# A change to a kernel

A Trainium2 kernel in Tile. Each change is traced through the code before it is run; then its result is given, and at the end why.

## The inputs

The reference program's inputs, by name, type and shape:

~~~text
x: float32 [1, 128, 256]
ctx_768: float32 [1, 12544, 192]
L0_xattn_Wq: float32 [256, 256]
L0_xattn_bq: float32 [256]
L0_xattn_Wk: float32 [192, 256]
L0_xattn_bk: float32 [256]
L0_xattn_Wv: float32 [192, 256]
L0_xattn_bv: float32 [256]
L0_xattn_W1: float32 [256, 512]
L0_xattn_b1: float32 [512]
L0_xattn_W2: float32 [512, 256]
L0_xattn_b2: float32 [256]
L0_attn_c_attn_w: float32 [256, 768]
L0_attn_c_attn_b: float32 [768]
L0_attn_c_proj_w: float32 [256, 256]
L0_attn_c_proj_b: float32 [256]
L0_ffn_Wg: float32 [256, 8]
L0_ffn_bg: float32 [8]
L0_ffn_W1: float32 [8, 256, 1024]
L0_ffn_b1: float32 [8, 1024]
L0_ffn_W2: float32 [8, 1024, 256]
L0_ffn_b2: float32 [8, 256]
L1_xattn_Wq: float32 [256, 1024]
L1_xattn_Wk: float32 [192, 1024]
L1_xattn_Wv: float32 [192, 1024]
L1_xattn_Wo: float32 [1024, 256]
L1_xattn_bo: float32 [256]
L1_attn_W: float32 [256, 256]
L1_ffn_router_kernel_DE: float32 [256, 8]
L1_ffn_kernel_gating_EDF: float32 [8, 256, 512]
L1_ffn_kernel_up_EDF: float32 [8, 256, 512]
L1_ffn_kernel_down_EFD: float32 [8, 512, 256]
~~~

## The kernel

This version passes the check below. Parts that the changes do not touch are left out, as marked.

~~~python
# ... lines 1 to 4 stand in the diff
from concourse.masks import make_identity
from concourse._compat import with_exitstack
F32 = mybir.dt.float32
AF = mybir.ActivationFunctionType
ALU = mybir.AluOpType
AX = mybir.AxisListType
P = 128
D = 256
C = 192
SK = 12544
# ... lines 15 to 20 stand in the diff
COL_BQ, COL_BK, COL_XB1, COL_AQK, COL_B1 = 0, 2, 4, 8, 12
COLS = 76
@with_exitstack
# ... lines 24 to 40 stand in the diff
        k, n = ap.shape
        t = pool.tile([P, k // P, n], F32, tag=tag or name, name=name)
        nc.sync.dma_start(t, ap.rearrange("(c p) n -> p c n", p=P))
        return t
    def context_weight(pool, name, ap):
        n = ap.shape[1]
        lo = pool.tile([P, n], F32, tag=name + "_lo", name=name + "_lo")
        hi = pool.tile([P, n], F32, tag=name + "_hi", name=name + "_hi")
        nc.sync.dma_start(lo, ap[0:P, :])
        nc.sync.dma_start(hi[0:64, :], ap[P:C, :])
        nc.sync.dma_start(hi[64:P, :], ap[P:C, :])
        return lo, hi
    ident = const.tile([P, P], F32, name="ident")
    make_identity(nc, ident)
    ones = const.tile([P, P], F32, name="ones")
    nc.gpsimd.memset(ones, 1.0)
    headmask = const.tile([P, 8], F32, name="headmask")
    nc.gpsimd.memset(headmask, 1.0)
    nc.gpsimd.affine_select(
        out=headmask, in_=headmask, compare_op=ALU.is_ge, fill=0.0, base=0,
        pattern=[[-16, 8]], channel_multiplier=1,
    )
    nc.gpsimd.affine_select(
# ... lines 64 to 69 stand in the diff
        out=causal, in_=causal, compare_op=ALU.is_ge, fill=-1e10, base=0,
        pattern=[[-1, P]], channel_multiplier=1,
    )
    rank = const.tile([P, NE], F32, name="rank")
    for e in range(NE):
        nc.gpsimd.memset(rank[:, e : e + 1], float(NE - e))
    eps = const.tile([P, 1], F32, name="eps")
    nc.gpsimd.memset(eps, EPS)
    rows = const.tile([1, ROWS], F32, name="rows")
    cols = const.tile([P, COLS], F32, name="cols")
    nc.sync.dma_start(cols, a["cols"])
    nc.sync.dma_start(rows, a["rows"])
    def add_row(ps, off, n, start=False, rows=rows):
        nc.tensor.matmul(ps, ones[0:1, :], rows[0:1, off : off + n], start=start, stop=True)
# ... lines 84 to 95 left out
    def transposed(pool, t, n, name, tag):
        tT = pool.tile([P, n, P], F32, tag=tag, name=name)
        for g in range(0, n, 4):
            m = min(4, n - g)
            pt = ps_t(f"{name}_ps{g}")
            for i in range(m):
                nc.tensor.transpose(pt[:, i * P : (i + 1) * P], t[:, (g + i) * P : (g + i + 1) * P], ident)
            nc.vector.tensor_copy(tT[:, g : g + m, :].rearrange("p c n -> p (c n)"), pt[:, : m * P])
        return tT
# ... lines 105 to 108 left out
    def block_diagonal(pool, qT, chunk, qbd):
        nc.vector.tensor_tensor(
            qbd[:, 8 * chunk : 8 * chunk + 8, :],
            qT.unsqueeze(1).to_broadcast([P, 8, P]),
            headmask.unsqueeze(2).to_broadcast([P, 8, P]),
            ALU.mult,
        )
    def normalised(pool, acc, hd, name):
        rden = small.tile([P, NH], F32, tag="rden", name=name + "_rden")
        nc.vector.reciprocal(rden, acc[:, :, hd])
        o = pool.tile([P, NH, hd], F32, tag="o", name=name)
        nc.vector.tensor_tensor(
# ... lines 121 to 257 stand in the diff
        pr = small.tile([P, NE], F32, tag="r_e", name=name + "_e")
        nc.scalar.activation(pr, logits, AF.Exp, bias=nmax)
        tot = small.tile([P, 1], F32, tag="r_tot", name=name + "_tot")
        nc.vector.tensor_reduce(tot, pr, AX.X, ALU.add)
        rtot = small.tile([P, 1], F32, tag="r_rtot", name=name + "_rtot")
        nc.vector.reciprocal(rtot, tot)
        prob = small.tile([P, NE], F32, tag="r_p", name=name + "_p")
        nc.vector.tensor_scalar(prob, pr, rtot, None, ALU.mult)
        best = []
        for i in range(2):
# ... lines 268 to 271 left out
            first = small.tile([P, 1], F32, tag=f"r_first{i}", name=f"{name}_first{i}")
# ... lines 273 to 280 left out
        return best
    def combined(best, ws, scale, name):
        w = small.tile([P, NE], F32, tag="r_w", name=name + "_w")
        nc.vector.tensor_scalar(w, best[0][1], ws[0], None, ALU.mult)
        w2 = small.tile([P, NE], F32, tag="r_w2", name=name + "_w2")
        nc.vector.scalar_tensor_tensor(w2, best[1][1], ws[1], w, ALU.mult, ALU.add)
        w3 = small.tile([P, NE], F32, tag="r_w3", name=name + "_w3")
# ... lines 288 to 308 stand in the diff
                    nc.tensor.matmul(
                        pq[:, :P], xwq[:, c, j * P : (j + 1) * P], xnT[:, c, :], start=(c == 0), stop=(c == 1)
                    )
                qT = work.tile([P, P], F32, tag="qT", name=f"x0_qT{j}", bufs=2)
# ... lines 313 to 323 stand in the diff
                for c in range(2):
                    nc.tensor.matmul(
# ... lines 326 to 332 stand in the diff
                    ALU.add, ALU.max,
                )
            py = ps_mm("x0_py")
            for f in range(4):
# ... lines 337 to 342 stand in the diff
            kT = work.tile([P, 2, P], F32, name="a0_kT")
            for j in range(4):
# ... lines 345 to 351 stand in the diff
                    qT = work.tile([P, P], F32, tag="qT", name=f"a0_qT{j}", bufs=2)
                    nc.vector.tensor_scalar(qT, pq[:, :P], b, 0.25, ALU.add, ALU.mult)
                    block_diagonal(work, qT, j, qbd)
                else:
# ... lines 356 to 362 stand in the diff
            nc.vector.tensor_copy(v[:, :, 0:16], pv[:, :D].rearrange("p (h d) -> p h d", d=16))
            acc = work.tile([P, NH, 17], F32, name="a0_acc")
            for g in range(2):
                st = ps_wide(f"a0_s{g}").rearrange("p a (b n) -> p (a b) n", n=P)
                for e in range(8):
                    nc.tensor.matmul(st[:, e, :], qbd[:, 8 * g + e, :], kT[:, g, :], start=True, stop=True)
                sm = work.tile([P, 8, P], F32, tag="sm", name=f"a0_sm{g}", bufs=2)
# ... lines 370 to 376 left out
                pT = transposed(work, p.rearrange("p e n -> p (e n)"), 8, f"a0_pT{g}", tag="apT")
                av = ps_mm(f"a0_av{g}")
# ... lines 379 to 384 left out
                )
            o = normalised(work, acc, 16, "a0_o")
            oT = transposed(work, o, 2, "a0_oT", tag="oT")
            py = ps_mm("a0_py")
            for c in range(2):
                nc.tensor.matmul(py[:, :D], oT[:, c, :], cpw[:, c, :], start=(c == 0), stop=False)
            add_row(py[:, :D], ROW_PROJ, D)
# ... lines 392 to 400 stand in the diff
            nc.tensor.matmul(pl[:, :NE], xnT[:, c, :], wg[:, c, :], start=(c == 0), stop=False)
        add_row(pl[:, :NE], ROW_BG, NE)
        best = router(pl[:, :NE], "f0")
        den = small.tile([P, 1], F32, tag="den", name="f0_den")
        nc.vector.tensor_scalar(den, best[0][0], best[1][0], 1e-6, ALU.add, ALU.add)
        rden = small.tile([P, 1], F32, tag="rden1", name="f0_rden")
# ... lines 407 to 419 stand in the diff
            nc.vector.tensor_tensor(hb, st, b1.unsqueeze(2).to_broadcast([P, 8, P]), ALU.add)
            hT = work.tile([P, 8, P], F32, tag="hT", name=f"f0_hT{e}")
# ... lines 422 to 440 stand in the diff
            for i in range(4):
# ... lines 442 to 462 stand in the diff
        xn, xnT = layernorm(x, "ln4")
        pc = ps_mm("a1_pc")
        for c in range(2):
            nc.tensor.matmul(pc[:, :D], ones, awT[:, c, :], start=(c == 0), stop=(c == 1))
        wsum = work.tile([P, D], F32, name="a1_wsum")
        nc.scalar.copy(wsum, pc[:, :D])
        ps = ps_mm("a1_ps")
# ... lines 470 to 485 left out
        vs = small.tile([P, 1], F32, tag="s_vs", name="a1_vs")
# ... lines 487 to 493 left out
        rs = small.tile([P, 1], F32, tag="s_rs", name="a1_rs")
# ... lines 495 to 506 left out
    with tc.tile_pool(name="l1f", bufs=2) as work:
        _, xnT = layernorm(x, "ln5")
# ... lines 509 to 513 left out
        nc.vector.tensor_tensor(dif, best[1][0], best[0][0], ALU.subtract)
        e2 = small.tile([P, 1], F32, tag="e2", name="f1_e2")
        nc.scalar.activation(e2, dif, AF.Exp)
        den = small.tile([P, 1], F32, tag="den", name="f1_den")
        nc.vector.tensor_scalar(den, e2, 1.0, None, ALU.add)
        rden = small.tile([P, 1], F32, tag="rden1", name="f1_rden")
# ... lines 520 to 536 stand in the diff
            fuse = work.tile([P, 4, P], F32, tag="fuse", name=f"f1_fuse{e}")
            nc.vector.tensor_tensor(fuse.rearrange("p f n -> p (f n)"), st[:, 1, :], act, ALU.mult)
            py = ps_mm(f"f1_py{e}")
            for f in range(4):
                nc.tensor.matmul(py[:, :D], fuse[:, f, :], wd[:, f, :], start=(f == 0), stop=(f == 3))
            y = xp.tile([P, D], F32, tag="x", name=f"x6_{e}")
# ... lines 543 to 587 left out
~~~

## The check

Each version is built for the chip and then run in the instruction-level simulator with its race detector on. The run must end, and the outputs must be finite and agree with the reference within bounds. A version can fail by a data race, a semaphore race, a deadlock, NaN or inf, wrong values, a read of memory that it has not written, or a refusal by the build. The simulator fills memory that was never written with NaN and refuses most reads of bytes that still belong to an earlier tile. Tile gives a tile its slot at its first write; tiles of one tag take their slots in the order in which the code first writes them, while other ready work may be reordered; a deadlock over slots is found when the kernel is built. The race detector takes semaphore waits and drains, with what follows from them, as order. Queue order serves between TensorE's matmuls and transposes, except in the row-tile case below; on another engine it does not order a compute instruction's write after an earlier compute instruction's read, whatever the distance. It also counts as data races, when nothing orders them, two engines on one PSUM bank and 32-partition quadrant, reads included; two matmuls from different row tiles of one tiling mode into one bank and quadrant; and two Pool instructions in which different Q7 cores both read or both write the same 16 partitions, the cores being counted from each operand's start partition. A wait on an engine's compute instruction covers its earlier compute instructions. Most reads of SBUF or PSUM bytes last written under another tensor's name are refused, padding included.

## Change 1, to the kernel above

~~~diff
--- before.py
+++ after.py
@@ -1,4 +1,4 @@
-from contextlib import ExitStack
+from contextlib import ExitStack, contextmanager
 import concourse.bass as bass
 import concourse.tile as tile
 from concourse import mybir
@@ -15,6 +15,8 @@
 NH = 16
 NE = 8
 KB = 512
+SB = 1024
+RING = 27
 EPS = 1e-5
 ROW_BV, ROW_XB2, ROW_AV, ROW_PROJ, ROW_BO, ROW_BG = 0, 256, 512, 768, 1024, 1280
 ROWS = 1288
@@ -24,17 +26,27 @@
 def perceiver(ctx: ExitStack, tc: tile.TileContext, a: dict, out: bass.AP):
     nc = tc.nc
     const = ctx.enter_context(tc.tile_pool(name="const", bufs=1))
-    ctxp = ctx.enter_context(tc.tile_pool(name="ctxp", bufs=1))
-    ffnw = ctx.enter_context(tc.tile_pool(name="ffnw", bufs=2))
+    ring = ctx.enter_context(tc.tile_pool(name="ring", bufs=RING))
     xp = ctx.enter_context(tc.tile_pool(name="xp", bufs=2))
     small = ctx.enter_context(tc.tile_pool(name="small", bufs=4))
-    psum = ctx.enter_context(tc.tile_pool(name="psum", bufs=2, space=bass.MemoryType.PSUM))
-    def ps_wide(name):
-        return psum.tile([P, 2, KB], F32, tag="wide", name=name)
-    def ps_t(name):
-        return psum.tile([P, KB], F32, tag="t", name=name)
-    def ps_mm(name):
-        return psum.tile([P, KB], F32, tag="mm", name=name)
+    banks = {}
+    @contextmanager
+    def psum_pool(name, w):
+        with tc.tile_pool(name=name, bufs=2, space=bass.MemoryType.PSUM) as pool:
+            banks["pool"], banks["w"] = pool, w
+            yield pool
+    def ps_s(name):
+        return banks["pool"].tile([P, 2, KB], F32, tag="s", name=name)
+    def ps_w(name):
+        return banks["pool"].tile([P, KB], F32, tag="w", name=name, bufs=banks["w"])
+    def slot(name):
+        return ring.tile([P, 2 * KB], F32, tag="p", name=name)
+    def slot_weight(name, ap):
+        k, n = ap.shape
+        t = slot(name)[:, : (k // P) * n].rearrange("p (c n) -> p c n", n=n)
+        nc.sync.dma_start(t, ap.rearrange("(c p) n -> p c n", p=P))
+        return t
+    ps_wide, ps_t, ps_mm = ps_s, ps_w, ps_w
     x = xp.tile([P, D], F32, tag="x", name="x0")
     nc.sync.dma_start(x, a["x"][0])
     def weight(pool, name, ap, tag=None):
@@ -64,6 +76,11 @@
         out=headmask, in_=headmask, compare_op=ALU.is_ge, fill=0.0, base=15,
         pattern=[[16, 8]], channel_multiplier=-1,
     )
+    parity = const.tile([P, 2], F32, name="parity")
+    for u in range(2):
+        nc.vector.tensor_reduce(
+            parity[:, u : u + 1], headmask.rearrange("p (i u) -> p u i", u=2)[:, u, :], AX.X, ALU.add
+        )
     causal = const.tile([P, P], F32, name="causal")
     nc.gpsimd.memset(causal, 0.0)
     nc.gpsimd.affine_select(
@@ -121,137 +138,67 @@
             o, acc[:, :, 0:hd], rden.unsqueeze(2).to_broadcast([P, NH, hd]), ALU.mult
         )
         return o.rearrange("p h d -> p (h d)")
-    NB = (SK + KB - 1) // KB
-    ctx_lo, ctx_hi = [], []
-    def load_context():
-        for i in range((NB + 1) // 2):
-            k0 = i * 2 * KB
-            w = min(2 * KB, SK - k0)
-            lo = ctxp.tile([P, w], F32, tag=f"ctx_lo{i}", name=f"ctx_lo{i}")
-            hi = ctxp.tile([P, min(KB, w)], F32, tag=f"ctx_hi{i}", name=f"ctx_hi{i}")
-            nc.sync.dma_start(lo, a["ctxT"][0:P, k0 : k0 + w])
-            for s in range(0, w, KB):
-                n = min(KB, w - s)
-                r = 64 * (s // KB)
-                nc.sync.dma_start(hi[r : r + 64, :n], a["ctxT"][P:C, k0 + s : k0 + s + n])
-            ctx_lo.append(lo)
-            ctx_hi.append(hi)
-    def cross_attention(work, name, hd, head_q, wk, wv, bk=None, bv=None):
-        hpc = P // hd
-        ppc = hpc // 2
-        npair = NH // 2
-        acc = work.tile([P, NH, hd + 1], F32, tag="acc", name=name + "_acc", bufs=1)
-        negmax = [
-            work.tile([P, NH], F32, tag=f"negmax{i}", name=f"{name}_negmax{i}", bufs=1) for i in range(2)
-        ]
-        steps = [(b, p) for b in range(NB) for p in range(npair)]
-        kvs, scores = {}, {}
-        def project(t):
-            b, pair = steps[t]
-            if pair % ppc:
-                return
-            j = pair // ppc
-            n = min(KB, SK - b * KB)
-            nk = n // P
-            lo = ctx_lo[b // 2][:, (b % 2) * KB : (b % 2) * KB + n]
-            r = 64 * (b % 2)
-            hi = ctx_hi[b // 2][r : r + 64, :n]
-            js = slice(j * P, (j + 1) * P)
-            pk = ps_mm(f"{name}_pk{b}_{j}")
-            nc.tensor.matmul(pk[:, :n], wk[0][:, js], lo, start=True, stop=False)
-            nc.tensor.matmul(pk[:, :n], wk[1][r : r + 64, js], hi, start=False, stop=True)
-            kT = work.tile([P, KB], F32, tag="kT", name=f"{name}_kT{b}_{j}", bufs=3)
-            if bk is None:
-                nc.scalar.copy(kT[:, :n], pk[:, :n])
-            else:
-                nc.scalar.activation(kT[:, :n], pk[:, :n], AF.Identity, bias=cols[:, bk + j : bk + j + 1])
-            pv = ps_mm(f"{name}_pv{b}_{j}")
-            for kc in range(nk):
+    NS = (SK + SB - 1) // SB
+    def load_context(pool, name, s, bufs):
+        k0 = s * SB
+        n = min(SB, SK - k0)
+        h = n // 2
+        lo = pool.tile([P, SB], F32, tag="ctx_lo", name=name + "_lo", bufs=bufs)
+        hi = pool.tile([P, SB // 2], F32, tag="ctx_hi", name=name + "_hi", bufs=bufs)
+        nc.sync.dma_start(lo[:, :n], a["ctxT"][0:P, k0 : k0 + n])
+        for r in range(2):
+            nc.sync.dma_start(
+                hi[64 * r : 64 * r + 64, :h], a["ctxT"][P:C, k0 + r * h : k0 + (r + 1) * h]
+            )
+        return lo, hi, h
+    def project_keys(name, wk, cx, j):
+        lo, hi, h = cx
+        ps = [ps_w(f"{name}_{r}") for r in range(2)]
+        js = slice(j * P, (j + 1) * P)
+        def tiled():
+            for r in range(2):
+                rs = slice(64 * r, 64 * r + 64)
+                nc.tensor.matmul(ps[r][:, :h], wk[1][rs, js], hi[rs, :h], start=True, stop=False)
+        def whole(r):
+            nc.tensor.matmul(ps[r][:, :h], wk[0][:, js], lo[:, r * h : (r + 1) * h], start=False, stop=True)
+        return ps, tiled, whole
+    def project_values(name, wv, cx, j):
+        lo, hi, h = cx
+        ps = [ps_w(f"{name}_{r}") for r in range(2)]
+        js = slice(j * P, (j + 1) * P)
+        def tiled():
+            for kc in range(h // P):
                 ks = slice(kc * P, (kc + 1) * P)
-                nc.tensor.matmul(pv[:, ks], lo[:, ks], wv[0][:, js], start=True, stop=False)
-                nc.tensor.matmul(pv[:, ks], hi[:, ks], wv[1][r : r + 64, js], start=False, stop=True)
-            v = work.tile([P, 4, hpc, hd + 1], F32, tag="v", name=f"{name}_v{b}_{j}", bufs=3)
-            nc.gpsimd.memset(v[:, :, :, hd : hd + 1], 1.0)
-            src = pv[:, :n].rearrange("p (k h d) -> p k h d", h=hpc, d=hd)
-            if bv is None:
-                nc.vector.tensor_copy(v[:, :nk, :, 0:hd], src)
-            else:
-                for kc in range(nk):
-                    nc.vector.tensor_tensor(
-                        v[:, kc, :, 0:hd], src[:, kc],
-                        bv[:, js].rearrange("p (h d) -> p h d", d=hd), ALU.add,
-                    )
-            kvs[b, j] = (kT, v)
-        def score(t):
-            b, pair = steps[t]
-            n = min(KB, SK - b * KB)
-            kT, _ = kvs[b, pair // ppc]
-            st = ps_wide(f"{name}_s{b}_{pair}")
-            for u in range(2):
-                q, r0, r1 = head_q(2 * pair + u)
-                nc.tensor.matmul(st[:, u, :n], q, kT[r0:r1, :n], start=True, stop=True)
-            scores[t] = st
-        def attend(t):
-            b, pair = steps[t]
-            n = min(KB, SK - b * KB)
-            nk = n // P
-            st = scores.pop(t)
-            _, v = kvs[b, pair // ppc]
-            hs = slice(2 * pair, 2 * pair + 2)
-            now, old = negmax[b % 2], negmax[1 - b % 2]
-            if b == 0:
-                nc.vector.tensor_reduce(now[:, hs], st[:, :, :n], AX.X, ALU.max, negate=True)
-            else:
-                mine = small.tile([P, 2], F32, tag="mine", name=f"{name}_mine{t}")
-                nc.vector.tensor_reduce(mine, st[:, :, :n], AX.X, ALU.max, negate=True)
-                nc.vector.tensor_tensor(now[:, hs], mine, old[:, hs], ALU.min)
-                fall = small.tile([P, 2], F32, tag="fall", name=f"{name}_fall{t}")
-                nc.vector.tensor_tensor(fall, now[:, hs], old[:, hs], ALU.subtract)
-                keep = small.tile([P, 2], F32, tag="keep", name=f"{name}_keep{t}")
-                nc.scalar.activation(keep, fall, AF.Exp)
-            p = work.tile([P, 2, KB], F32, tag="p", name=f"{name}_p{t}", bufs=2)
-            for u in range(2):
-                h = 2 * pair + u
-                nc.scalar.activation(p[:, u, :n], st[:, u, :n], AF.Exp, bias=now[:, h : h + 1])
-            av = ps_mm(f"{name}_av{t}")
-            for u in range(2):
-                pt = ps_t(f"{name}_pt{t}_{u}")
-                for kc in range(nk):
-                    ks = slice(kc * P, (kc + 1) * P)
-                    nc.tensor.transpose(pt[:, ks], p[:, u, ks], ident)
-                pT = work.tile([P, KB], F32, tag="pT", name=f"{name}_pT{t}_{u}", bufs=3)
-                if u == 0:
-                    nc.vector.tensor_copy(pT[:, :n], pt[:, :n])
-                else:
-                    nc.scalar.copy(pT[:, :n], pt[:, :n])
-                e = (2 * pair + u) % hpc
-                for kc in range(nk):
+                for r in range(2):
+                    rs = slice(64 * r, 64 * r + 64)
                     nc.tensor.matmul(
-                        av[:, u * (hd + 1) : (u + 1) * (hd + 1)],
-                        pT[:, kc * P : (kc + 1) * P], v[:, kc, e, :],
-                        start=(kc == 0), stop=(kc == nk - 1),
-                    )
-            if b == 0:
-                nc.vector.tensor_copy(
-                    acc[:, hs, :].rearrange("p h d -> p (h d)"), av[:, : 2 * (hd + 1)]
+                        ps[r][:, ks], hi[rs, ks], wv[1][rs, js], start=(kc == 0), stop=False,
+                        skip_group_check=True,
+                    )
+        def whole(r):
+            for kc in range(h // P):
+                nc.tensor.matmul(
+                    ps[r][:, kc * P : (kc + 1) * P], lo[:, r * h + kc * P : r * h + (kc + 1) * P],
+                    wv[0][:, js], start=False, stop=True, skip_group_check=True,
                 )
-            else:
-                for u in range(2):
-                    h = 2 * pair + u
-                    nc.vector.scalar_tensor_tensor(
-                        acc[:, h, :], acc[:, h, :], keep[:, u : u + 1],
-                        av[:, u * (hd + 1) : (u + 1) * (hd + 1)], ALU.mult, ALU.add,
-                    )
-        project(0)
-        project(1)
-        score(0)
-        for t in range(len(steps)):
-            if t + 2 < len(steps):
-                project(t + 2)
-            if t + 1 < len(steps):
-                score(t + 1)
-            attend(t)
-        return acc
+        return ps, tiled, whole
+    def turned(name, src):
+        pt = ps_w(name)
+        m = src.shape[1]
+        for i in range(m):
+            nc.tensor.transpose(pt[:, i * P : (i + 1) * P], src[:, i, :], ident)
+        return pt[:, : m * P].rearrange("p (m q) -> p m q", q=P)
+    def diagonal(dst, negm):
+        _, m, n, _ = dst.shape
+        nc.vector.tensor_tensor(
+            dst, ident.unsqueeze(1).unsqueeze(1).to_broadcast([P, m, n, P]),
+            negm.rearrange("p (a u) -> p a u", a=m).unsqueeze(3).to_broadcast([P, m, n, P]), ALU.mult,
+        )
+    def evacuated(i, dst, src):
+        if i:
+            nc.scalar.copy(dst, src)
+        else:
+            nc.vector.tensor_copy(dst, src)
     def router(logits, name):
         nmax = small.tile([P, 1], F32, tag="r_nmax", name=name + "_nmax")
         nc.vector.tensor_reduce(nmax, logits, AX.X, ALU.max, negate=True)
@@ -288,21 +235,35 @@
         nc.vector.tensor_scalar(w3, w2, scale, None, ALU.mult)
         return w3
     with tc.tile_pool(name="l0w", bufs=1) as lw:
-        xwq = weight(lw, "xwq", a["L0_xattn_Wq"])
+        xwq = slot_weight("xwq", a["L0_xattn_Wq"])
         xwk = context_weight(lw, "xwk", a["L0_xattn_Wk"])
         xwv = context_weight(lw, "xwv", a["L0_xattn_Wv"])
-        load_context()
-        xw1 = weight(lw, "xw1", a["L0_xattn_W1"])
-        xw2 = weight(lw, "xw2", a["L0_xattn_W2"])
-        caw = weight(lw, "caw", a["L0_attn_c_attn_w"])
-        cpw = weight(lw, "cpw", a["L0_attn_c_proj_w"])
-        with tc.tile_pool(name="l0x", bufs=1) as work:
+        with psum_pool("ps0", 3) as pp, tc.tile_pool(name="l0x", bufs=1) as work:
+            AHEAD, LAG = 4, 13
+            NV = 6
+            sbs = [(j, s) for j in range(2) for s in range(NS)]
+            groups = [(m, g) for m, (j, s) in enumerate(sbs) for g in range(min(SB, SK - s * SB) // 256)]
+            per_octet = len(groups) // 2
+            first = [t % per_octet % 10 == 0 for t in range(len(groups))]
+            last = [t + 1 == len(groups) or first[t + 1] for t in range(len(groups))]
+            range_of, start_of = [], []
+            for t in range(len(groups)):
+                if first[t]:
+                    start_of.append(t)
+                range_of.append(len(start_of) - 1)
+            kTs, ps, mx, spreads, os, deferred = {}, {}, {}, {}, {}, {}
+            vs = [work.tile([P, 8, 152], F32, name=f"x0_v{i}") for i in range(NV)]
+            for v in vs:
+                nc.gpsimd.memset(v, 1.0)
+            acc = [work.tile([P, 2, 4, 17], F32, name=f"x0_acc{j}") for j in range(2)]
+            negmax = [[work.tile([P, 8], F32, name=f"x0_negmax{j}_{i}") for i in range(2)] for j in range(2)]
+            ctxs = {}
             _, xnT = layernorm(x, "ln0")
             pb = ps_mm("bvb_ps")
             add_row(pb[:, :D], ROW_BV, D, start=True)
             bvb = work.tile([P, D], F32, name="bvb")
             nc.vector.tensor_copy(bvb, pb[:, :D])
-            qbd = work.tile([P, NH, P], F32, tag="qbd", name="x0_qbd")
+            qz = work.tile([P, 2, 2, P], F32, name="x0_qz")
             for j in range(2):
                 pq = ps_mm(f"x0_pq{j}")
                 for c in range(2):
@@ -313,11 +274,204 @@
                 nc.vector.tensor_scalar(
                     qT, pq[:, :P], cols[:, COL_BQ + j : COL_BQ + j + 1], 0.25, ALU.add, ALU.mult
                 )
-                block_diagonal(work, qT, j, qbd)
-            acc = cross_attention(
-                work, "x0", 16, lambda h: (qbd[:, h, :], 0, P), xwk, xwv, bk=COL_BK, bv=bvb
-            )
-            o = normalised(work, acc, 16, "x0_o")
+                for u in range(2):
+                    nc.vector.tensor_scalar(qz[:, j, u, :], qT, parity[:, u : u + 1], None, ALU.mult)
+            def pieces(t):
+                if t >= len(groups):
+                    return [], [], []
+                m, g = groups[t]
+                j, s = sbs[m]
+                if g == 0:
+                    ctxs[m] = load_context(work, f"x0_ctx{m}", s, 2)
+                    kTs[m] = work.tile([P, SB], F32, tag="kT", name=f"x0_kT{m}", bufs=3)
+                lo, hi, h = ctxs[m]
+                v = vs[m % NV]
+                bias = cols[:, COL_BK + j : COL_BK + j + 1]
+                tiled, whole, out = [], [], []
+                def keys_out(r, src):
+                    nc.vector.tensor_scalar(kTs[m][:, r * h : (r + 1) * h], src[:, :h], bias, None, ALU.add)
+                def values_out(r, src):
+                    n = h // P
+                    nc.vector.tensor_copy(
+                        v[:, r * n : (r + 1) * n, 0:136].rearrange("p k (h d) -> p k h d", d=17)[:, :, :, 0:16],
+                        src[:, :h].rearrange("p (k h d) -> p k h d", h=8, d=16),
+                    )
+                def first_half(kind, make, w, evacuate):
+                    unit = make(f"x0_{kind}{m}", w, ctxs[m], j)
+                    tiled.append(unit[1])
+                    whole.append(lambda: unit[2](0))
+                    out.append(lambda: evacuate(0, unit[0][0]))
+                    deferred[m, kind] = lambda: unit[2](1), lambda: evacuate(1, unit[0][1])
+                def second_half(kind):
+                    wh, ev = deferred.pop((m, kind))
+                    whole.append(wh)
+                    out.append(ev)
+                short = s == NS - 1
+                if g == 0:
+                    first_half("k", project_keys, xwk, keys_out)
+                if g == 1 or short:
+                    second_half("k")
+                if g == 2 or short:
+                    first_half("v", project_values, xwv, values_out)
+                if g == 3 or short:
+                    second_half("v")
+                return tiled, whole, out
+            def scores(t):
+                m, g = groups[t]
+                st = [ps_s(f"x0_s{t}_{k}") for k in range(2)]
+                for c in range(2):
+                    ks = slice((2 * g + c) * P, (2 * g + c + 1) * P)
+                    for i in range(4):
+                        rs = slice(32 * i, 32 * i + 32)
+                        nc.tensor.matmul(
+                            st[i // 2][:, i % 2, 256 * c : 256 * c + 256], kTs[m][rs, ks],
+                            qz[rs, sbs[m][0]].rearrange("p u q -> p (u q)"), start=True, stop=True,
+                        )
+                return st
+            def maxima(t, st):
+                if first[t]:
+                    return
+                b = range_of[t]
+                if t == start_of[b] + 1:
+                    mx[b] = work.tile([P, 2, 2, KB], F32, tag="mx", name=f"x0_mx{b}")
+                    old = [p.rearrange("p (a n) -> p a n", a=2) for p in ps[t - 1]]
+                else:
+                    old = [mx[b][:, k] for k in range(2)]
+                for k in range(2):
+                    nc.vector.tensor_tensor(mx[b][:, k], st[k], old[k], ALU.max)
+                if last[t]:
+                    nc.vector.tensor_tensor(
+                        mx[b][:, :, :, 0:256], mx[b][:, :, :, 0:256], mx[b][:, :, :, 256:512], ALU.max
+                    )
+            def copies(t, st):
+                ps[t] = [slot(f"x0_p{t}_{k}") for k in range(2)]
+                for k in range(2):
+                    nc.scalar.copy(ps[t][k], st[k].rearrange("p a n -> p (a n)"))
+            def range_maximum(b):
+                j = b // (len(start_of) // 2)
+                now, old = negmax[j][b % 2], negmax[j][1 - b % 2]
+                fresh = b % (len(start_of) // 2) == 0
+                for k in range(2):
+                    hs = slice(4 * k, 4 * k + 4)
+                    pt = ps_w(f"x0_mt{b}_{k}")
+                    for i in range(2):
+                        for u in range(2):
+                            e = 2 * i + u
+                            nc.tensor.transpose(
+                                pt[:, e * P : (e + 1) * P], mx[b][:, k, i, u * P : (u + 1) * P], ident
+                            )
+                    view = pt.rearrange("p (m q) -> p m q", q=P)
+                    if fresh:
+                        nc.vector.tensor_reduce(now[:, hs], view, AX.X, ALU.max, negate=True)
+                    else:
+                        mine = small.tile([P, 4], F32, tag="mine", name=f"x0_mine{b}_{k}")
+                        nc.vector.tensor_reduce(mine, view, AX.X, ALU.max, negate=True)
+                        nc.vector.tensor_tensor(now[:, hs], mine, old[:, hs], ALU.min)
+                    diagonal(mx[b][:, k, :, 256:512].rearrange("p a (u q) -> p a u q", q=P), now[:, hs])
+                if fresh:
+                    return None
+                fall = small.tile([P, 8], F32, tag="fall", name=f"x0_fall{b}")
+                nc.vector.tensor_tensor(fall, now, old, ALU.subtract)
+                keep = small.tile([P, 8], F32, tag="keep", name=f"x0_keep{b}")
+                nc.scalar.activation(keep, fall, AF.Exp)
+                return keep
+            def range_spread(b):
+                spreads[b] = work.tile([P, 2, 2, 256], F32, tag="spread", name=f"x0_spread{b}", bufs=2)
+                for k in range(2):
+                    pb = ps_w(f"x0_mb{b}_{k}")
+                    nc.tensor.matmul(pb, ones, mx[b][:, k, :, 256:512], start=True, stop=True)
+                    nc.scalar.copy(spreads[b][:, k].rearrange("p a n -> p (a n)"), pb)
+            def shifted(t):
+                for k in range(2):
+                    p = ps[t][k].rearrange("p (a c n) -> p a c n", a=2, c=2)
+                    nc.gpsimd.tensor_tensor(
+                        p, p, spreads[range_of[t]][:, k].unsqueeze(2).to_broadcast([P, 2, 2, 256]), ALU.add
+                    )
+            def exponents(t):
+                for k in range(2):
+                    nc.scalar.activation(ps[t][k], ps[t][k], AF.Exp)
+            def attend(t):
+                m, g = groups[t]
+                b = range_of[t]
+                if first[t]:
+                    os[b] = pp.tile([P, KB], F32, tag="o", name=f"x0_o{b}", bufs=1)
+                p = ps.pop(t)
+                v = vs[m % NV]
+                for c in range(2):
+                    for u in range(2):
+                        for i in range(4):
+                            n0 = KB * (i % 2) + 256 * c + P * u
+                            nc.tensor.matmul(
+                                os[b][32 * i : 32 * i + 32, u * P : (u + 1) * P],
+                                v[:, 2 * g + c, 17 * (2 * i + u) : 17 * (2 * i + u) + 32],
+                                p[i // 2][:, n0 : n0 + P],
+                                start=(first[t] and c == 0 and u == 0), stop=(last[t] and c == 1),
+                                skip_group_check=True,
+                            )
+            def collected(b):
+                oT = work.tile([P, 2, P], F32, tag="oT", name=f"x0_oT{b}", bufs=1)
+                nc.vector.tensor_copy(oT.rearrange("p u q -> p (u q)"), os.pop(b)[:, 0:256])
+                return oT
+            def gather(b, oT, keep):
+                pt = turned(f"x0_ot{b}", oT)
+                src = pt.rearrange("p u (i d) -> p u i d", i=4)[:, :, :, 0:17]
+                dst = acc[b // (len(start_of) // 2)]
+                if keep is None:
+                    nc.vector.tensor_copy(dst, src)
+                    return
+                kview = keep.rearrange("p (i u) -> p u i", u=2).unsqueeze(3).to_broadcast([P, 2, 4, 17])
+                nc.gpsimd.tensor_tensor(dst, dst, kview, ALU.mult)
+                nc.vector.tensor_tensor(dst, dst, src, ALU.add)
+            with tc.manual_schedule():
+                for t in range(AHEAD):
+                    for part in pieces(t):
+                        for f in part:
+                            f()
+                keeps = {}
+                for t in range(len(groups) + LAG):
+                    live = t < len(groups)
+                    if t >= LAG:
+                        attend(t - LAG)
+                        if last[t - LAG]:
+                            oT = collected(range_of[t - LAG])
+                    st = scores(t) if live else None
+                    tiled, whole, evict = pieces(t + AHEAD)
+                    for f in tiled:
+                        f()
+                    if live:
+                        copies(t, st)
+                        maxima(t, st)
+                    chain = 1 <= t <= len(groups) and last[t - 1]
+                    if chain:
+                        b = range_of[t - 1]
+                        keeps[b] = range_maximum(b)
+                    for f in whole:
+                        f()
+                    if t >= LAG and last[t - LAG]:
+                        gather(range_of[t - LAG], oT, keeps.pop(range_of[t - LAG]))
+                    for f in evict:
+                        f()
+                    if chain:
+                        range_spread(b)
+                    if 0 <= t - LAG + 2 < len(groups):
+                        shifted(t - LAG + 2)
+                    if 0 <= t - LAG + 1 < len(groups):
+                        exponents(t - LAG + 1)
+            xw1 = slot_weight("xw1", a["L0_xattn_W1"])
+            xw2 = slot_weight("xw2", a["L0_xattn_W2"])
+            caw = [slot_weight(f"caw{c}", a["L0_attn_c_attn_w"][c * P : (c + 1) * P]) for c in range(2)]
+            cpw = slot_weight("cpw", a["L0_attn_c_proj_w"])
+            om = work.tile([P, D], F32, name="x0_om")
+            for j in range(2):
+                rden = small.tile([P, 8], F32, tag="rden", name=f"x0_rden{j}")
+                rview = rden.rearrange("p (u i) -> p u i", u=2)
+                nc.vector.reciprocal(rview, acc[j][:, :, :, 16])
+                nc.vector.tensor_tensor(
+                    om[:, j * P : (j + 1) * P].rearrange("p (i u d) -> p u i d", u=2, d=16),
+                    acc[j][:, :, :, 0:16], rview.unsqueeze(3).to_broadcast([P, 2, 4, 16]), ALU.mult,
+                )
+            o = work.tile([P, D], F32, name="x0_o")
+            nc.vector.tensor_tensor(o, om, bvb, ALU.add)
             oT = transposed(work, o, 2, "x0_oT", tag="oT")
             ph = ps_mm("x0_ph")
             for f in range(4):
@@ -326,7 +480,7 @@
                         ph[:, f * P : (f + 1) * P], xw1[:, c, f * P : (f + 1) * P], oT[:, c, :],
                         start=(c == 0), stop=(c == 1),
                     )
-            hT = work.tile([P, 4, P], F32, name="x0_hT")
+            hT = slot("x0_hT")[:, :KB].rearrange("p (f n) -> p f n", n=P)
             for f in range(4):
                 nc.vector.tensor_scalar(
                     hT[:, f, :], ph[:, f * P : (f + 1) * P], cols[:, COL_XB1 + f : COL_XB1 + f + 1], 0.0,
@@ -337,6 +491,7 @@
                 nc.tensor.matmul(py[:, :D], hT[:, f, :], xw2[:, f, :], start=(f == 0), stop=False)
             add_row(py[:, :D], ROW_XB2, D)
             x = residual(x, py[:, :D], "x1")
+        ctx.enter_context(psum_pool("ps1", 4))
         with tc.tile_pool(name="l0a", bufs=1) as work:
             _, xnT = layernorm(x, "ln1")
             qbd = work.tile([P, NH, P], F32, tag="qbd", name="a0_qbd")
@@ -345,7 +500,7 @@
                 pq = ps_mm(f"a0_pq{j}")
                 for c in range(2):
                     nc.tensor.matmul(
-                        pq[:, :P], caw[:, c, j * P : (j + 1) * P], xnT[:, c, :], start=(c == 0), stop=(c == 1)
+                        pq[:, :P], caw[c][:, 0, j * P : (j + 1) * P], xnT[:, c, :], start=(c == 0), stop=(c == 1)
                     )
                 b = cols[:, COL_AQK + j : COL_AQK + j + 1]
                 if j < 2:
@@ -356,7 +511,7 @@
                     nc.scalar.activation(kT[:, j - 2, :], pq[:, :P], AF.Identity, bias=b)
             pv = ps_mm("a0_pv")
             for c in range(2):
-                nc.tensor.matmul(pv[:, :D], xnT[:, c, :], caw[:, c, 2 * D : 3 * D], start=(c == 0), stop=False)
+                nc.tensor.matmul(pv[:, :D], xnT[:, c, :], caw[c][:, 0, 2 * D : 3 * D], start=(c == 0), stop=False)
             add_row(pv[:, :D], ROW_AV, D)
             v = work.tile([P, NH, 17], F32, name="a0_v")
             nc.gpsimd.memset(v[:, :, 16:17], 1.0)
@@ -392,9 +547,12 @@
             x = residual(x, py[:, :D], "x2")
     lw = ctx.enter_context(tc.tile_pool(name="l1w", bufs=1))
     wg = weight(lw, "wg", a["L0_ffn_Wg"])
+    awT = weight(lw, "awT", a["L1_attn_WT"])
+    wr = weight(lw, "wr", a["L1_ffn_router_kernel_DE"])
     with tc.tile_pool(name="l0f", bufs=2) as work:
-        b2 = work.tile([1, NE * D], F32, name="f0_b2", bufs=1)
-        nc.sync.dma_start(b2, a["L0_ffn_b2"].rearrange("(o e) d -> o (e d)", o=1))
+        b2s = [slot(f"f0_b2_{i}")[0:1, :] for i in range(2)]
+        for i in range(2):
+            nc.sync.dma_start(b2s[i], a["L0_ffn_b2"][4 * i : 4 * i + 4].rearrange("(o e) d -> o (e d)", o=1))
         _, xnT = layernorm(x, "ln2")
         pl = ps_mm("f0_pl")
         for c in range(2):
@@ -407,13 +565,13 @@
         nc.vector.reciprocal(rden, den)
         we = combined(best, (best[0][0], best[1][0]), rden, "f0")
         for e in range(NE):
-            w1 = weight(ffnw, f"f0_w1_{e}", a["L0_ffn_W1"][e], tag="w1")
-            w2 = weight(ffnw, f"f0_w2_{e}", a["L0_ffn_W2"][e], tag="w2")
+            w1 = [slot_weight(f"f0_w1_{e}_{c}", a["L0_ffn_W1"][e, c * P : (c + 1) * P]) for c in range(2)]
+            w2 = [slot_weight(f"f0_w2_{e}_{c}", a["L0_ffn_W2"][e, c * 512 : (c + 1) * 512]) for c in range(2)]
             st = ps_wide(f"f0_h{e}").rearrange("p a (b n) -> p (a b) n", n=P)
             for f in range(8):
                 for c in range(2):
                     nc.tensor.matmul(
-                        st[:, f, :], w1[:, c, f * P : (f + 1) * P], xnT[:, c, :], start=(c == 0), stop=(c == 1)
+                        st[:, f, :], w1[c][:, 0, f * P : (f + 1) * P], xnT[:, c, :], start=(c == 0), stop=(c == 1)
                     )
             hb = work.tile([P, 8, P], F32, tag="hb", name=f"f0_hb{e}")
             b1 = cols[:, COL_B1 + 8 * e : COL_B1 + 8 * e + 8]
@@ -422,19 +580,20 @@
             nc.scalar.activation(hT, hb, AF.Gelu_apprx_tanh)
             py = ps_mm(f"f0_py{e}")
             for f in range(8):
-                nc.tensor.matmul(py[:, :D], hT[:, f, :], w2[:, f, :], start=(f == 0), stop=False)
-            add_row(py[:, :D], e * D, D, rows=b2)
+                nc.tensor.matmul(py[:, :D], hT[:, f, :], w2[f // 4][:, f % 4, :], start=(f == 0), stop=False)
+            add_row(py[:, :D], (e % 4) * D, D, rows=b2s[e // 4])
             y = xp.tile([P, D], F32, tag="x", name=f"x3_{e}")
             nc.vector.scalar_tensor_tensor(y, py[:, :D], we[:, e : e + 1], x, ALU.mult, ALU.add)
             x = y
-    ywq = weight(lw, "ywq", a["L1_xattn_Wq"])
-    ywk = context_weight(lw, "ywk", a["L1_xattn_Wk"])
-    ywv = context_weight(lw, "ywv", a["L1_xattn_Wv"])
-    ywo = weight(lw, "ywo", a["L1_xattn_Wo"])
-    awT = weight(lw, "awT", a["L1_attn_WT"])
-    wr = weight(lw, "wr", a["L1_ffn_router_kernel_DE"])
     with tc.tile_pool(name="l1x", bufs=1) as work:
+        ywk = context_weight(work, "ywk", a["L1_xattn_Wk"])
+        ywv = context_weight(work, "ywv", a["L1_xattn_Wv"])
+        PASSES, LAG = NH // 2, NS + 1
+        periods = [(j, s) for j in range(PASSES) for s in range(NS)]
+        NP = len(periods)
+        ctxs, kTs, vs, ps, mx, sums, spreads, os = {}, {}, {}, {}, {}, {}, {}, {}
         _, xnT = layernorm(x, "ln3")
+        ywq = [slot_weight(f"ywq{c}", a["L1_xattn_Wq"][c * P : (c + 1) * P]) for c in range(2)]
         qT = work.tile([P, 8, P], F32, name="x1_qT")
         for g in range(2):
             pq = ps_mm(f"x1_pq{g}")
@@ -442,21 +601,188 @@
                 j = 4 * g + i
                 for c in range(2):
                     nc.tensor.matmul(
-                        pq[:, i * P : (i + 1) * P], ywq[:, c, j * P : (j + 1) * P], xnT[:, c, :],
+                        pq[:, i * P : (i + 1) * P], ywq[c][:, 0, j * P : (j + 1) * P], xnT[:, c, :],
                         start=(c == 0), stop=(c == 1),
                     )
             nc.vector.tensor_scalar(
                 qT[:, 4 * g : 4 * g + 4, :].rearrange("p j n -> p (j n)"), pq, 0.125, None, ALU.mult
             )
-        def head_q(h):
-            r = 64 * (h % 2)
-            return qT[r : r + 64, h // 2, :], r, r + 64
-        acc = cross_attention(work, "x1", 64, head_q, ywk, ywv)
-        o = normalised(work, acc, 64, "x1_o")
-        oT = transposed(work, o, 8, "x1_oT", tag="oT")
+        oT = work.tile([P, 8, P], F32, name="x1_oT")
+        def tiles_of(s):
+            n = min(SB, SK - s * SB) // P
+            return [(0, 4), (4, 4)] if n == 8 else [(0, n)]
+        def context(t):
+            ctxs[t] = load_context(work, f"x1_ctx{t}", (t + 1) % NS, 2)
+        def keys(t):
+            j, s = periods[t]
+            kTs[t] = work.tile([P, SB], F32, tag="kT", name=f"x1_kT{t}", bufs=2)
+            cx = ctxs[t - 1]
+            h = cx[2]
+            pk, tiled, whole = project_keys(f"x1_k{t}", ywk, cx, j)
+            def out(r):
+                dst = kTs[t][:, r * h : (r + 1) * h]
+                if r:
+                    nc.scalar.copy(dst, pk[r][:, :h])
+                else:
+                    nc.vector.tensor_copy(dst, pk[r][:, :h])
+            return tiled, whole, out
+        def values(t):
+            j, s = periods[t]
+            vs[t] = work.tile([P, 8, P], F32, tag="v", name=f"x1_v{t}", bufs=3)
+            cx = ctxs[t + LAG - 2]
+            n = cx[2] // P
+            pv, tiled, whole = project_values(f"x1_v{t}", ywv, cx, j)
+            def out(r):
+                nc.scalar.copy(
+                    vs[t][:, r * n : (r + 1) * n, :].rearrange("p k d -> p (k d)"), pv[r][:, : n * P]
+                )
+            return tiled, whole, out
+        def scores(t):
+            j, s = periods[t]
+            sts = []
+            for i, (c0, n) in enumerate(tiles_of(s)):
+                st = ps_s(f"x1_s{t}_{i}")
+                for c in range(n):
+                    ks = slice((c0 + c) * P, (c0 + c + 1) * P)
+                    for u in range(2):
+                        rs = slice(64 * u, 64 * u + 64)
+                        nc.tensor.matmul(
+                            st[:, u, c * P : (c + 1) * P], kTs[t][rs, ks], qT[rs, j, :], start=True, stop=True
+                        )
+                sts.append(st[:, :, : n * P])
+            return sts
+        def scores_kept(p, n):
+            return p.rearrange("p (a n) -> p a n", a=2)[:, :, : n * P]
+        def copies(t, sts):
+            ps[t] = []
+            for i, st in enumerate(sts):
+                p = slot(f"x1_p{t}_{i}")
+                nc.scalar.copy(scores_kept(p, st.shape[2] // P), st)
+                ps[t].append(p)
+        def maxima(t, sts):
+            j, s = periods[t]
+            for i, st in enumerate(sts):
+                n = st.shape[2] // P
+                if s == 0 and i == 0:
+                    mx[j] = work.tile([P, 2, KB], F32, tag="mx", name=f"x1_mx{j}")
+                    continue
+                old = scores_kept(ps[t][0], 4) if s == 0 and i == 1 else mx[j][:, :, : n * P]
+                nc.vector.tensor_tensor(mx[j][:, :, : n * P], st, old, ALU.max)
+            if s == NS - 1:
+                for w in (256, 128):
+                    nc.vector.tensor_tensor(mx[j][:, :, :w], mx[j][:, :, :w], mx[j][:, :, w : 2 * w], ALU.max)
+        def pass_maximum(j):
+            pt = turned(f"x1_mt{j}", mx[j][:, :, 0:P])
+            negm = small.tile([P, 2], F32, tag="negm", name=f"x1_negm{j}")
+            nc.vector.tensor_reduce(negm, pt, AX.X, ALU.max, negate=True)
+            diagonal(mx[j][:, :, P : 2 * P].unsqueeze(2), negm)
+        def pass_spread(j):
+            spreads[j] = work.tile([P, 2, P], F32, tag="spread", name=f"x1_spread{j}", bufs=2)
+            pb = ps_w(f"x1_mb{j}")
+            nc.tensor.matmul(pb[:, : 2 * P], ones, mx[j][:, :, P : 2 * P], start=True, stop=True)
+            nc.scalar.copy(spreads[j].rearrange("p u q -> p (u q)"), pb[:, : 2 * P])
+        def shifted(t):
+            j, s = periods[t]
+            for p, (c0, n) in zip(ps[t], tiles_of(s)):
+                v = p.rearrange("p (a c q) -> p a c q", a=2, q=P)[:, :, :n, :]
+                nc.gpsimd.tensor_tensor(
+                    v, v, spreads[j].unsqueeze(2).to_broadcast([P, 2, n, P]), ALU.add
+                )
+        def exponents(t):
+            j, s = periods[t]
+            for p, (c0, n) in zip(ps[t], tiles_of(s)):
+                v = scores_kept(p, n)
+                nc.scalar.activation(v, v, AF.Exp)
+        def attend(t):
+            j, s = periods[t]
+            o = ps_w(f"x1_o{t}")
+            total = sum(n for c0, n in tiles_of(s))
+            for p, (c0, n) in zip(ps[t], tiles_of(s)):
+                for c in range(n):
+                    for u in range(2):
+                        us = slice(64 * u, 64 * u + 64)
+                        n0 = KB * u + c * P
+                        nc.tensor.matmul(
+                            o[us, 0:P], vs[t][:, c0 + c, us], p[:, n0 : n0 + P], start=(c0 + c == 0),
+                            stop=(c0 + c == total - 1), skip_group_check=True,
+                        )
+            return o
+        def added(t, o):
+            j, s = periods[t]
+            for i, (p, (c0, n)) in enumerate(zip(ps[t], tiles_of(s))):
+                v = scores_kept(p, n)
+                if s == 0 and i == 0:
+                    sums[j] = work.tile([P, 2, KB], F32, tag="sums", name=f"x1_sums{j}", bufs=2)
+                    continue
+                dst = sums[j][:, :, : n * P]
+                old = scores_kept(ps[t][0], 4) if s == 0 else dst
+                nc.vector.tensor_tensor(dst, v, old, ALU.add)
+            if s == 0:
+                os[j] = work.tile([P, P], F32, tag="o", name=f"x1_oacc{j}", bufs=2)
+                nc.vector.tensor_copy(os[j], o[:, 0:P])
+            else:
+                nc.vector.tensor_tensor(os[j], o[:, 0:P], os[j], ALU.add)
+            del ps[t]
+        def pass_end(j):
+            pd = ps_w(f"x1_den{j}")
+            for c in range(4):
+                for u in range(2):
+                    nc.tensor.matmul(
+                        pd[64 * u : 64 * u + 64, 0:P], ones[:, 0:64], sums[j][:, u, c * P : (c + 1) * P],
+                        start=(c == 0), stop=(c == 3), skip_group_check=True,
+                    )
+            rden = work.tile([P, P], F32, tag="rd", name=f"x1_rden{j}")
+            nc.vector.reciprocal(rden, pd[:, 0:P])
+            nc.vector.tensor_tensor(oT[:, j, :], os[j], rden, ALU.mult)
+        with tc.manual_schedule():
+            context(-1)
+            tiled, whole, evict = keys(0)
+            tiled()
+            for r in range(2):
+                whole(r)
+            for r in range(2):
+                evict(r)
+            for t in range(NP + LAG + 1):
+                before, live = t - LAG, t < NP
+                o = attend(before) if 0 <= before < NP else None
+                if before > 0 and before % NS == 0:
+                    pass_end(before // NS - 1)
+                sts = scores(t) if live else None
+                if t + 1 < NP or 0 <= t - LAG + 2 < NP:
+                    context(t)
+                units = [keys(t + 1)] if t + 1 < NP else []
+                nk = len(units)
+                if 0 <= t - LAG + 2 < NP:
+                    units.append(values(t - LAG + 2))
+                for u in units:
+                    u[0]()
+                if live:
+                    copies(t, sts)
+                if o is not None:
+                    added(before, o)
+                if live:
+                    maxima(t, sts)
+                for u in units[:nk]:
+                    u[1](0)
+                    u[1](1)
+                end = live and periods[t][1] == NS - 1
+                if end:
+                    pass_maximum(periods[t][0])
+                for u in units[nk:]:
+                    u[1](0)
+                    u[1](1)
+                if end:
+                    pass_spread(periods[t][0])
+                if 0 <= t - LAG + 1 < NP:
+                    shifted(t - LAG + 1)
+                    exponents(t - LAG + 1)
+                for u in units:
+                    u[2](0)
+                    u[2](1)
+        ywo = [slot_weight(f"ywo{i}", a["L1_xattn_Wo"][512 * i : 512 * i + 512]) for i in range(2)]
         py = ps_mm("x1_py")
         for j in range(8):
-            nc.tensor.matmul(py[:, :D], oT[:, j, :], ywo[:, j, :], start=(j == 0), stop=False)
+            nc.tensor.matmul(py[:, :D], oT[:, j, :], ywo[j // 4][:, j % 4, :], start=(j == 0), stop=False)
         add_row(py[:, :D], ROW_BO, D)
         x = residual(x, py[:, :D], "x4")
     with tc.tile_pool(name="l1a", bufs=1) as work:
@@ -520,17 +846,15 @@
         nc.vector.reciprocal(rden, den)
         we = combined(best, (1.0, e2), rden, "f1")
         for e in range(NE):
-            gu = ffnw.tile([P, 2, 2, 512], F32, tag="w1", name=f"f1_gu{e}")
-            nc.sync.dma_start(gu[:, 0], a["L1_ffn_kernel_gating_EDF"][e].rearrange("(c p) f -> p c f", p=P))
-            nc.sync.dma_start(gu[:, 1], a["L1_ffn_kernel_up_EDF"][e].rearrange("(c p) f -> p c f", p=P))
-            wd = weight(ffnw, f"f1_wd{e}", a["L1_ffn_kernel_down_EFD"][e], tag="w2")
+            gu = [slot_weight(f"f1_{k}{e}", a[f"L1_ffn_kernel_{k}_EDF"][e]) for k in ("gating", "up")]
+            wd = slot_weight(f"f1_wd{e}", a["L1_ffn_kernel_down_EFD"][e])
             st = ps_wide(f"f1_h{e}")
             for i in range(2):
                 for f in range(4):
                     fs = slice(f * P, (f + 1) * P)
                     for c in range(2):
                         nc.tensor.matmul(
-                            st[:, i, fs], gu[:, i, c, fs], xnT[:, c, :], start=(c == 0), stop=(c == 1)
+                            st[:, i, fs], gu[i][:, c, fs], xnT[:, c, :], start=(c == 0), stop=(c == 1)
                         )
             act = work.tile([P, 512], F32, tag="act", name=f"f1_act{e}")
             nc.scalar.activation(act, st[:, 0, :], AF.Silu)
~~~

### Trace

1. The hunks in order.
 - Imports, `SB`, `RING`: constants.
 - Pools: `ctxp` and `ffnw` go; `ring` (27 slots of 4 KiB, tag "p") comes. PSUM becomes `ps0`/`ps1`, with tags "s" (2 × 2 banks), "w" (3 or 4 banks) and, in `ps0`, "o" (1 bank).
 - `parity`: [P,2] from `headmask`.
 - `load_context`, `project_keys`, `project_values`, `turned`, `diagonal`: streamed context, row-tiled projections, transposes, a diagonal of maxima.
 - L0 cross-attention: 98 groups of 256 keys, delayed softmax, column-tiled attend.
 - Weights of `xw1`, `caw`, the two FFNs and `ywo` move to `slot_weight`; `hT` and `b2s` become slots; `awT` and `wr` load earlier.
 - L1 cross-attention: 8 passes × 13 periods, the same idea with 64-wide heads.

2. PSUM totals. `ps0` holds 4 + 3 + 1 = 8 banks; `ps1` holds 4 + 4 = 8. `ps0` leaves with its `with` before `ctx.enter_context(psum_pool("ps1", 4))`. Both fit exactly.

3. Do row tiles meet in one bank? In L0 `scores`, row tile i writes `st[i // 2][:, i % 2, ...]`: four row tiles, four banks. c=0 and c=1 share only their own tile's bank, and each group has one matmul, so the second `start=True` clears bits that nobody adds to. L1 `scores` gives row tile u the bank `st[:, u]`. `project_*` sends half r to `ps[r]`. The later `whole` matmuls have K=128, another tiling mode. Clear.

4. Do the accumulate bits hold? In `project_values`, `start=(kc == 0)` clears the whole bank once; kc=1..3 find clear bits and overwrite; `whole` then adds. The Trainium skill's PSUM page allows exactly this, start only on the first matmul in a bank and quadrant with disjoint columns after it. In L0 `attend`, each i writes quadrant 32i..32i+31 and starts at u=0, c=0; u=1 overwrites its own columns. In L1 `attend`, u=0 covers quadrants 0-1 and u=1 quadrants 2-3, each with its own start. Column tiles may share a bank.

5. Indices of L0. The slice `17 * (2 * i + u)` + 32 reaches 119 + 32 = 151 ≤ 152; columns 136..151 hold 1.0 from the memset, so padding rows are finite. `n0 = KB*(i%2)+256*c+P*u` matches the score layout (a, c, u, q). The maxima column e = 2i+u at offset 4k is head 4k+2i+u, which is head 2I+u for row tile I=2k+i. `keep` uses the same order. bv, added after division by the denominator, is equivalent.

6. Timing of L0. 49 groups per octet give ranges of 10,10,10,10,9. Range 0 ends at t=9, its chain and spread run at t=10, `shifted(0)` at t=11, `exponents(0)` at 12, `attend(0)` at 13. For start 40: last 48, chain 49, `shifted(40)` at 51. `mx` has one slot: its old reader `range_spread` runs at step start_b, its next first write at start_b+1. `keep` = exp(old max − new max), at most 1.

7. Ring in L0. `attend(t-13)` precedes `copies(t)`, so 13 groups × 2 = 26 slots. Fits. In L1, periods t-14..t-1 hold 27 slots (one short period) and `copies(t)` wants 2 more; those come from `ps[t-14]`, released by `added` on VectorE, whose inputs are finished by the earlier `attend`. VectorE does not wait there on this step's copies. Closed.

8. Tag "w" in L0. Short superblock, s=12, `pieces(48)` at step 44: `tiled` holds keys and values, so `ps` of both are four tiles against `bufs` 3 before any `whole`. Is that a deadlock? The fourth first write waits for the first key tile, released after `whole(0)` and its evacuation, which come later in the code. Those are not first writes under the tag, and they depend on earlier key matmuls and `kT`. With ready work allowed to pass a blocked write, as the check states, TensorE does them and the slot frees. With strict code order on TensorE it would hang. What `tc.manual_schedule()` enforces is not printed.

9. Tag "w" in L1. At t=12 keys and values take all four slots, then `turned` in `pass_maximum` is a fifth. Its release path (values' `whole`, keys' `u[2]`) also stands later in the code but depends on nothing of the blocked transpose. The same condition as step 8, so the same answer.

10. Chain steps of L0: at t=10, `pieces(14)` is g=2, with v0 and v1 live. No cycle.

11. Reuse of `vs`: superblock m-6 is last attended by about start_m−5 at the closest, while m's values land from start_m−2 (start_m−4 in the short superblock). L1: `values(t-12)` reads `ctxs[t]`, superblock (t+1)%13, equal to (t-12)%13. `keys(t+1)` also reads `ctxs[t]`. `v` has 3 buffers against two periods of life.

12. Unwritten reads? Short period: n=256, h=128; `hi[.., :h]`, `kT` to 256, two v tiles, `st[:, :, :256]` are what later lines read. `mx` and `sums` are made whole by i=1 of s=0. `slot("x0_hT")[:, :KB]` is written before use, and each weight slot's used columns are loaded by its DMA.

13. Legality. `shifted` and `gather`'s multiply on GpSimd touch SBUF only. `maxima` takes one PSUM input and one SBUF input. Scores copied by ScalarE and read by VectorE share banks, but within one tile, where Tile serialises them.

14. Space in L0: ring 108 KiB, `work` about 77 KiB, context weights 4, constants about 7, `xp` 2. Layernorm's tiles and part of `small` are left out, so the total cannot be formed; about 198 KiB of some 208 is visible, which is tight.

15. Weighing. Arithmetic, bits, banks and lags agree. The riskiest place is "w" at step 44 and at t=12, where more tiles are first written than slots exist before the older ones drain. It closes on the check's rule that other ready work may be reordered. A strict-order schedule would make it a deadlock, the main alternative, ahead of space. The forecast is a pass, with that reserve.

Verdict before the run: it passes the check (chance of passing: 60 in 100).

### Result

The version deadlocked.

~~~text
DeadlockException: Deadlock detected!
Tile x0_ctx14_lo_2310 (needed by I-2312, InstDMACopy from kernel.py::148) is waiting for a slot of tag 'ctx_lo' of pool 'l0x' (bufs=2); all of that tag's slots are held by x0_ctx12_lo_2073, x0_ctx13_lo_2131.
Tile x0_v12_1_2082 (needed by I-2086, InstMatmult from kernel.py::174) is waiting for a slot of tag 'w' of pool 'ps0' (bufs=3); all of that tag's slots are held by x0_k12_0_2079, x0_k12_1_2080, x0_v12_0_2081.
If the tiles on a line above must be live at the same time, raise bufs= for their tag or give some of them another tag.
  line 908, in kernel: with tile.TileContext(nc) as tc:
~~~

## Trying a fix

Step 8 found it: `x0_v12_1` is the fourth "w" tile against bufs=3, held by `x0_k12_0`, `x0_k12_1`, `x0_v12_0`; `x0_ctx14_lo` only follows. The key unit must drain before values start, since PSUM is full. Step 9's slip is mended likewise.

~~~diff
--- before.py
+++ after.py
@@ -312,4 +312,9 @@
                 if g == 1 or short:
                     second_half("k")
+                if short:
+                    for part in (tiled, whole, out):
+                        for f in part:
+                            f()
+                        part.clear()
                 if g == 2 or short:
                     first_half("v", project_values, xwv, values_out)
@@ -766,4 +771,6 @@
                     u[1](0)
                     u[1](1)
+                    u[2](0)
+                    u[2](1)
                 end = live and periods[t][1] == NS - 1
                 if end:
@@ -777,5 +784,5 @@
                     shifted(t - LAG + 1)
                     exponents(t - LAG + 1)
-                for u in units:
+                for u in units[nk:]:
                     u[2](0)
                     u[2](1)
~~~

At steps 44 and 93 both key tiles are now evacuated before `x0_v12_1` or its twin needs a slot, and no chain or gather falls there. In L1 the transposes of `pass_maximum` reuse a key tile's slot, whose evacuation now precedes them on VectorE and ScalarE. No tile is added, so space stays as it was. What remains is a fault that the deadlock hid, such as a race; a pass is more likely. Chance of passing: 73 in 100.

The patched version passed the check.

The run confirms that the patched version is built and passes; the patch cures the fault for the check (it was not run on a chip). "must drain before values start" is too strong: one key tile freed before `x0_v12_1` is first written is enough. In L1 the patch orders more than needed, evacuating both key halves early in each period that has keys. Those two hunks, run only together with the first, are not proven alone.

## Why change 1 failed

Where an engine's work keeps code order, a tile's first write that waits for a slot must not hold up the work that frees it: neither by standing ahead, on one engine, of work that the freeing needs, nor by leaving the freeing, on its own engine, behind work that waits for the tile. Here `x0_v12_1`'s first matmul stands on TensorE ahead of the `whole` matmuls that the key evacuations need. The build's refusal bears out that `tc.manual_schedule()` keeps that order here. Before the change no printed line stood under that call, and `project` evacuated `pk` into `kT` before `pv` was first written.

On a chip. The build stops while the instructions are being ordered, so no program exists and nothing reaches a chip.

The trace in hindsight. Step 8 reached the right place and count, then closed it on "ready work allowed to pass a blocked write". The check says only that such work may be reordered, and the code wraps this loop in `with tc.manual_schedule():`. The hand-split lists `tiled`, `whole` and `evict` suggest that their order is meant to be kept.

Step 9 made the same error. In code order, VectorE's `tensor_reduce` in `pass_maximum` waits on the blocked transpose and stands before the `u[2](0)` that would free a slot. On ScalarE, `u[2](1)` stands likewise behind the copy in `pass_spread`. A second deadlock at t=12 is likely from the code, but no run showed it on its own. The patched version evacuates both key halves before `pass_maximum`, so it lacks it.

Step 15 named strict order as the main alternative but ranked it below a pass.

To carry over. When a change puts hand-ordered work under `tc.manual_schedule()`, count the live tiles of each tag in code order, in the short last block and at pass ends too, and close an overfull count only where the freeing work can run with every engine in code order, not on possible reordering.
